# Expert-path and output-store synchronisation: buffer-free waits at chunk boundaries, and a pre-credited semaphore for the output accumulator

A Trainium2 kernel in raw Bass, reviewed for correctness before it was run.

## The reference

~~~python
import numpy as np
import jax
import jax.numpy as jnp
def _softmax(x, axis=-1):
    return jax.nn.softmax(x, axis=axis)
def _gelu(x):
    return jax.nn.gelu(x, approximate=True)
def _silu(x):
    return jax.nn.silu(x)
def _sigmoid(x):
    return jax.nn.sigmoid(x)
def _layernorm(x, axis=-1, eps=1e-05):
    m = jnp.mean(x, axis=axis, keepdims=True)
    v = jnp.var(x, axis=axis, keepdims=True)
    return (x - m) / jnp.sqrt(v + eps)
def _scatter_add(tgt, idx, src, axis=0):
    return tgt.at[idx].add(src)
def _segment_sum(src, seg, n):
    return jax.ops.segment_sum(src, seg, n)
kernel_name = 'mk_flamingo_gated_d1_seqx_r8_66cfca'
def setup_inputs(seed: int=0):
    np.random.seed(seed)
    _w = jnp.asarray
    def _rec_inputs():
        import jax
        import jax.numpy as jnp
        _rk = jax.random.key(seed)
        x = 7.22e-05 + 1 * jax.random.normal(jax.random.fold_in(_rk, 1), (32, 64, 128), jnp.float32)
        _lenS = 64 - jax.random.randint(jax.random.fold_in(_rk, 7), (32,), 0, max(1, 64 // 4) + 1, jnp.int32)
        _lenS2 = 64 - jax.random.randint(jax.random.fold_in(_rk, 8), (32,), 0, max(1, 64 // 4) + 1, jnp.int32)
        _ctx_1024P = jax.random.normal(jax.random.fold_in(_rk, 11), (32, 16, 128), jnp.float32)
        _ctx_1024c = jax.random.dirichlet(jax.random.fold_in(_rk, 511), 0.3 * jnp.ones((16,), jnp.float32), (32, 64))
        _ctx_1024t = jnp.einsum('bsk,bkd->bsd', _ctx_1024c, _ctx_1024P)
        _ctx_1024t = _ctx_1024t * jax.lax.rsqrt(jnp.mean(jnp.square(_ctx_1024t)) + 1e-12) * 0.953939
        ctx_1024 = 4.13588e-05 + 0.999923 * (_ctx_1024t + 0.3 * jax.random.normal(jax.random.fold_in(_rk, 611), (32, 64, 128), jnp.float32))
        _g = jax.random.normal(jax.random.fold_in(_rk, 9001), (2, 1), jnp.float32)
        _g = jnp.sign(_g) * jnp.maximum(jnp.abs(_g), 1.0) + (_g == 0) * 1.0
        g_xattn = _g[0]
        g_ffn = _g[1]
        return (x, ctx_1024, g_xattn, g_ffn)
    x, ctx_1024, g_xattn, g_ffn = _rec_inputs()
    def _L0_xattn_setup():
        import jax, jax.numpy as jnp
        import numpy as np
        D_MODEL = 128
        NHEAD = 16
        HEAD_DIM = D_MODEL // NHEAD
        key = jax.random.key(seed)
        ks = jax.random.split(key, 11)
        B, S, D = (4, 256, D_MODEL)
        scale = 1.0 / np.sqrt(D)
        inp = {'q': jax.random.normal(ks[0], (B, S, D), jnp.float32), 'k': jax.random.normal(ks[1], (B, S, D), jnp.float32), 'v': jax.random.normal(ks[2], (B, S, D), jnp.float32), 'Wq': jax.random.normal(ks[3], (D, D), jnp.float32) * scale, 'bq': jnp.zeros((D,), jnp.float32), 'Wk': jax.random.normal(ks[4], (D, D), jnp.float32) * scale, 'bk': jnp.zeros((D,), jnp.float32), 'Wv': jax.random.normal(ks[5], (D, D), jnp.float32) * scale, 'bv': jnp.zeros((D,), jnp.float32), 'Wo': jax.random.normal(ks[6], (D, D), jnp.float32) * scale, 'bo': jnp.zeros((D,), jnp.float32)}
        return inp
    _L0_xattn_all = _L0_xattn_setup()
    _L0_xattn_in = {k: v for k, v in _L0_xattn_all.items() if k in ('Wq', 'bq', 'Wk', 'bk', 'Wv', 'bv', 'Wo', 'bo')}
    del _L0_xattn_all
    def _L0_ffn_setup():
        import jax, jax.numpy as jnp
        import numpy as np
        NUM_EXPERTS = 8
        TOP_K = 2
        def _swiglu(x, w1, w2, w3):
            return jax.nn.silu(x @ w1) * (x @ w3) @ w2
        key = jax.random.key(seed)
        ks = jax.random.split(key, 9)
        B, S, D, H, E = (1, 128, 128, 128, NUM_EXPERTS)
        std = 0.02
        return {'x': jax.random.normal(ks[0], (B, S, D), jnp.float32), 'router_w': jax.random.normal(ks[1], (D, E), jnp.float32) * std, 'expert_bias': jnp.zeros((E,), jnp.float32), 'w1': jax.random.normal(ks[2], (E, D, H), jnp.float32) * std, 'w2': jax.random.normal(ks[3], (E, H, D), jnp.float32) * std, 'w3': jax.random.normal(ks[4], (E, D, H), jnp.float32) * std, 'sw1': jax.random.normal(ks[5], (D, H), jnp.float32) * std, 'sw2': jax.random.normal(ks[6], (H, D), jnp.float32) * std, 'sw3': jax.random.normal(ks[7], (D, H), jnp.float32) * std}
    _L0_ffn_all = _L0_ffn_setup()
    _L0_ffn_in = {k: v for k, v in _L0_ffn_all.items() if k in ('router_w', 'expert_bias', 'w1', 'w2', 'w3', 'sw1', 'sw2', 'sw3')}
    del _L0_ffn_all
    return {'x': x, 'ctx_1024': ctx_1024, 'g_xattn': g_xattn, 'g_ffn': g_ffn, 'L0_xattn_Wq': _L0_xattn_in['Wq'], 'L0_xattn_bq': _L0_xattn_in['bq'], 'L0_xattn_Wk': _L0_xattn_in['Wk'], 'L0_xattn_bk': _L0_xattn_in['bk'], 'L0_xattn_Wv': _L0_xattn_in['Wv'], 'L0_xattn_bv': _L0_xattn_in['bv'], 'L0_xattn_Wo': _L0_xattn_in['Wo'], 'L0_xattn_bo': _L0_xattn_in['bo'], 'L0_ffn_router_w': _L0_ffn_in['router_w'], 'L0_ffn_expert_bias': _L0_ffn_in['expert_bias'], 'L0_ffn_w1': _L0_ffn_in['w1'], 'L0_ffn_w2': _L0_ffn_in['w2'], 'L0_ffn_w3': _L0_ffn_in['w3'], 'L0_ffn_sw1': _L0_ffn_in['sw1'], 'L0_ffn_sw2': _L0_ffn_in['sw2'], 'L0_ffn_sw3': _L0_ffn_in['sw3']}
def reference(x, ctx_1024, g_xattn, g_ffn, L0_xattn_Wq, L0_xattn_bq, L0_xattn_Wk, L0_xattn_bk, L0_xattn_Wv, L0_xattn_bv, L0_xattn_Wo, L0_xattn_bo, L0_ffn_router_w, L0_ffn_expert_bias, L0_ffn_w1, L0_ffn_w2, L0_ffn_w3, L0_ffn_sw1, L0_ffn_sw2, L0_ffn_sw3):
    import jax
    import jax.numpy as jnp
    def _L0_xattn_ref(q, k, v, Wq, bq, Wk, bk, Wv, bv, Wo, bo):
        import jax, jax.numpy as jnp
        import numpy as np
        D_MODEL = 128
        NHEAD = 16
        HEAD_DIM = D_MODEL // NHEAD
        B, S, D = q.shape
        H, Hd = (NHEAD, HEAD_DIM)
        qh = (q @ Wq.T + bq).reshape(B, S, H, Hd).transpose(0, 2, 1, 3)
        kh = (k @ Wk.T + bk).reshape(B, S, H, Hd).transpose(0, 2, 1, 3)
        vh = (v @ Wv.T + bv).reshape(B, S, H, Hd).transpose(0, 2, 1, 3)
        scores = jnp.einsum('bhqd,bhkd->bhqk', qh, kh) / jnp.sqrt(jnp.float32(Hd))
        attn = jax.nn.softmax(scores, axis=-1)
        out = jnp.einsum('bhqk,bhkd->bhqd', attn, vh)
        out = out.transpose(0, 2, 1, 3).reshape(B, S, D)
        return out @ Wo.T + bo
    def _L0_ffn_ref(x, router_w, expert_bias, w1, w2, w3, sw1, sw2, sw3):
        import jax, jax.numpy as jnp
        import numpy as np
        NUM_EXPERTS = 8
        TOP_K = 2
        def _swiglu(x, w1, w2, w3):
            return jax.nn.silu(x @ w1) * (x @ w3) @ w2
        B, S, D = x.shape
        E, K = (NUM_EXPERTS, TOP_K)
        N = B * S
        x_flat = x.reshape(N, D)
        logits = x_flat @ router_w
        scores = jax.nn.softmax(logits.astype(jnp.float32), axis=-1)
        _, sel = jax.lax.top_k(scores + expert_bias[None, :], K)
        top_scores = jnp.take_along_axis(scores, sel, axis=-1)
        flat_exp = sel.reshape(-1)
        order = jnp.argsort(flat_exp)
        exp_sorted = flat_exp[order]
        routed_input = x_flat[order // K]
        routed_output = jnp.zeros_like(routed_input)
        for e in range(E):
            mask = (exp_sorted == e)[:, None]
            y_e = _swiglu(routed_input, w1[e], w2[e], w3[e])
            routed_output = routed_output + jnp.where(mask, y_e, 0.0)
        unsorted = jnp.zeros((N * K, D), routed_output.dtype).at[order].set(routed_output)
        unsorted = unsorted.reshape(N, K, D)
        out_experts = jnp.einsum('nk,nkd->nd', top_scores, unsorted)
        shared_out = _swiglu(x_flat, sw1, sw2, sw3)
        return (shared_out + out_experts).reshape(B, S, D)
    x = x + jnp.tanh(g_xattn[0]) * _L0_xattn_ref(_layernorm(x, axis=-1), ctx_1024, ctx_1024, L0_xattn_Wq, L0_xattn_bq, L0_xattn_Wk, L0_xattn_bk, L0_xattn_Wv, L0_xattn_bv, L0_xattn_Wo, L0_xattn_bo)
    x = x + jnp.tanh(g_ffn[0]) * _L0_ffn_ref(_layernorm(x, axis=-1), L0_ffn_router_w, L0_ffn_expert_bias, L0_ffn_w1, L0_ffn_w2, L0_ffn_w3, L0_ffn_sw1, L0_ffn_sw2, L0_ffn_sw3)
    return x
_drawn_inputs = setup_inputs
def setup_inputs(seed=0):
    import zlib
    import numpy as np
    out = dict(_drawn_inputs(seed))
    spreads = {'L0_xattn_bq': (0.0, 0.439),
     'L0_xattn_bk': (0.0, 0.8),
     'L0_xattn_bv': (0.0, 0.1),
     'L0_xattn_bo': (0.0, 0.1),
     'L0_ffn_expert_bias': (0.0, 0.8)}
    factors = {'L0_ffn_router_w': 8.0,
     'L0_ffn_w1': 8.0,
     'L0_ffn_w2': 8.0,
     'L0_ffn_w3': 8.0,
     'L0_ffn_sw1': 8.0,
     'L0_ffn_sw2': 8.0,
     'L0_ffn_sw3': 8.0}
    for name, (base, spread) in spreads.items():
        noise = np.random.default_rng([zlib.crc32(name.encode()), seed]).standard_normal(out[name].shape)
        drawn = base * np.exp(spread * noise) if base else spread * noise
        out[name] = jnp.asarray(drawn.astype(out[name].dtype))
    for name, factor in factors.items():
        out[name] = (out[name] * factor).astype(out[name].dtype)
    return out
~~~

## The kernel before

This version passed the check below.

~~~python
from contextlib import ExitStack
import numpy as np
import concourse.bass as bass
from concourse import mybir
F32 = mybir.dt.float32
F32R = mybir.dt.float32r
I32 = mybir.dt.int32
ALU = mybir.AluOpType
ACT = mybir.ActivationFunctionType
AX_X = mybir.AxisListType.X
D = 128
HEADS, HD = 16, 8
SEQ = 64
CHUNK = 512
PAIRS = CHUNK // D
UNITS = 2 * PAIRS
UH = HEADS // 2
QUAD = 32
COLT = D // QUAD
EXPERTS = 8
ALL_E = EXPERTS + 1
EPS = 1e-5
SCALE = float(HD) ** -0.5
RSQRT_SEED = 1597463007.0
NEWTON = 3
C_ID, C_EYE, C_NEG, C_DEN, C_LOW, C_MASK = 0, 128, 160, 288, 352, 416
C_ALL = 418
def constants():
    c = np.zeros((D, C_ALL), np.float32)
    p = np.arange(D)
    c[:, C_ID:C_ID + D] = np.eye(D)
    c[p, C_EYE + p % QUAD] = 1.0
    for b in range(2):
        c[b * SEQ:b * SEQ + QUAD, C_NEG + b * SEQ:C_NEG + (b + 1) * SEQ] = -1.0
    den = c[:, C_DEN:C_DEN + 64].reshape(D, 2, 2, 2, HD)
    for b in range(2):
        for hh in range(2):
            den[b * SEQ:(b + 1) * SEQ, hh, hh, b, :] = 1.0
        c[b * SEQ:(b + 1) * SEQ, C_MASK + b] = 1.0
    low = c[:, C_LOW:C_LOW + 64].reshape(D, EXPERTS, EXPERTS)
    for e in range(EXPERTS):
        low[:, e, :e] = 1.0
    return c
def block_program(nc, x, ctx_t, consts, wq_t, wk_t, wv_t, wo_t, wo_b, cols, bo, gates,
                  router, ebias, w1, w2, w3, sw1, sw2, sw3, out):
    tokens = x.shape[0]
    NCH = tokens // CHUNK
    ctx = ExitStack()
    with ctx:
        def sb(name, shape, dt=F32):
            return ctx.enter_context(nc.sbuf_tensor(name, shape, dt))
        def bank(name):
            return ctx.enter_context(nc.psum_tensor(name, [D, 512], F32))
        def sem(name):
            return ctx.enter_context(nc.semaphore(name))
        cst = sb("cst", [D, C_ALL])
        wq = sb("wq", [D, D])
        wk = sb("wk", [D, D])
        wv = sb("wv", [D, D])
        wo = sb("wo", [D, D])
        wob = sb("wob", [D, 2, 2, D])
        col = sb("col", [D, 3])
        bo_row = sb("bo_row", [D, D])
        gate_in = sb("gate_in", [D, 2])
        rw = sb("rw", [D, EXPERTS])
        eb = sb("eb", [D, EXPERTS])
        W1 = sb("W1", [D, ALL_E, D])
        W2 = sb("W2", [D, ALL_E, D])
        W3 = sb("W3", [D, ALL_E, D])
        negr = sb("negr", [D, D], F32R)
        tg = sb("tg", [D, 2])
        bv_rep = sb("bv_rep", [D, D])
        bias_sum = sb("bias_sum", [D, D])
        bias_row = sb("bias_row", [D, D])
        ident = cst[:, C_ID:C_ID + D]
        eye = cst[:, C_EYE:C_EYE + QUAD]
        low = cst[:, C_LOW:C_LOW + 64]
        xc = sb("xc", [D, PAIRS, D])
        ctxT = sb("ctxT", [D, CHUNK])
        xn = sb("xn", [D, PAIRS, D])
        xnT = sb("xnT", [D, CHUNK])
        qT = sb("qT", [D, CHUNK])
        kT = sb("kT", [D, CHUNK])
        q_blk = sb("q_blk", [D, HEADS, CHUNK])
        v_w = sb("v_w", [D, PAIRS, HEADS, QUAD])
        xres = sb("xres", [D, PAIRS, D])
        m_part = sb("m_part", [D, 16])
        m_other = sb("m_other", [D, 16])
        m_all = sb("m_all", [D, 16])
        m_exp = sb("m_exp", [D, 2, 512], F32R)
        P = sb("P", [D, 2, HEADS, SEQ])
        rden = sb("rden", [D, D])
        U = sb("U", [D, D])
        x2 = sb("x2", [D, PAIRS, D])
        x2n = sb("x2n", [D, PAIRS, D])
        x2nT = sb("x2nT", [D, CHUNK])
        st = [sb(f"st{n}", [D, PAIRS, 6]) for n in range(2)]
        dm = [sb(f"dm{n}", [D, PAIRS]) for n in range(2)]
        sm = [sb(f"sm{n}", [D, PAIRS]) for n in range(2)]
        cv = [sb(f"cv{n}", [D, PAIRS]) for n in range(2)]
        mean = [sb(f"mean{n}", [D, PAIRS]) for n in range(2)]
        neg_half = [sb(f"neg_half{n}", [D, PAIRS]) for n in range(2)]
        var = [sb(f"var{n}", [D, PAIRS]) for n in range(2)]
        half = [sb(f"half{n}", [D, PAIRS]) for n in range(2)]
        rstd = [sb(f"rstd{n}", [D, PAIRS]) for n in range(2)]
        three_halves = sb("three_halves", [D, PAIRS])
        nwt = [sb(f"nwt{n}", [D, PAIRS]) for n in range(2)]
        lg = sb("lg", [D, PAIRS, EXPERTS])
        lmax = sb("lmax", [D, PAIRS])
        lexp = sb("lexp", [D, PAIRS, EXPERTS])
        lsum = sb("lsum", [D, PAIRS])
        score = sb("score", [D, PAIRS, EXPERTS])
        biased = sb("biased", [D, PAIRS, EXPERTS])
        above = sb("above", [D, PAIRS, EXPERTS, EXPERTS])
        level = sb("level", [D, PAIRS, EXPERTS, EXPERTS])
        rank = sb("rank", [D, PAIRS, EXPERTS])
        gate = sb("gate", [D, PAIRS, EXPERTS])
        th = sb("th", [D, CHUNK])
        sl = sb("sl", [D, CHUNK])
        h = sb("h", [D, 2, CHUNK])
        acc = sb("acc", [D, PAIRS, D])
        SC = [bank("SC0"), bank("SC1")]
        AV = bank("AV")
        M0 = bank("M0")
        M1 = bank("M1")
        A1, A3, Y = bank("A1"), bank("A3"), bank("Y")
        base_in = sem("base_in")
        moe_in = sem("moe_in")
        x_in = sem("x_in")
        ctx_in = sem("ctx_in")
        qblk_in = sem("qblk_in")
        out_stored = sem("out_stored")
        set_pool = sem("set_pool")
        three_ready = sem("three_ready")
        set_dve = sem("set_dve")
        tg_ready = sem("tg_ready")
        bias_mm = sem("bias_mm")
        bias_ready = sem("bias_ready")
        ln_step = [sem("ln1_step"), sem("ln2_step")]
        half_done = [sem("half1_done"), sem("half2_done")]
        seeded = [sem("seeded1"), sem("seeded2")]
        newton = [sem("newton1"), sem("newton2")]
        xn_ready = sem("xn_ready")
        xT_mm = sem("xT_mm")
        xT_ready = sem("xT_ready")
        k_mm = sem("k_mm")
        k_ready = sem("k_ready")
        v_mm = sem("v_mm")
        v_ready = sem("v_ready")
        q_mm = sem("q_mm")
        q_ready = sem("q_ready")
        xres_ready = sem("xres_ready")
        s_mm = sem("s_mm")
        part_ready = sem("part_ready")
        other_ready = sem("other_ready")
        m_ready = sem("m_ready")
        mexp_ready = sem("mexp_ready")
        shift_mm = sem("shift_mm")
        p_ready = sem("p_ready")
        av_mm = sem("av_mm")
        rden_ready = sem("rden_ready")
        u_ready = sem("u_ready")
        wo_mm = sem("wo_mm")
        x2_ready = sem("x2_ready")
        x2n_ready = sem("x2n_ready")
        x2T_mm = sem("x2T_mm")
        x2T_ready = sem("x2T_ready")
        rt_mm = sem("rt_mm")
        lg_ready = sem("lg_ready")
        ldiff_ready = sem("ldiff_ready")
        lexp_ready = sem("lexp_ready")
        gate_step = sem("gate_step")
        a1_mm = sem("a1_mm")
        a3_mm = sem("a3_mm")
        th_ready = sem("th_ready")
        sl_ready = sem("sl_ready")
        h_ready = sem("h_ready")
        y_mm = sem("y_mm")
        acc_done = sem("acc_done")
        BASE = 12 * 16
        LN_STEPS = PAIRS + 8
        NEWTON_STEPS = 4 * NEWTON
        GATE_STEPS = 12
        QB = 16 * HEADS
        def wait(eng, s, value):
            if not isinstance(value, int) or value > 0:
                eng.wait_ge(s, value)
        block = ctx.enter_context(nc.Block())
        @block.sync
        def _(sp):
            def load_chunk(n):
                wait(sp, v_mm, n)
                sp.dma_start(ctxT[:], ctx_t[:, bass.ts(n, CHUNK)]).then_inc(ctx_in, 16)
                wait(sp, xn_ready, n)
                wait(sp, xres_ready, n)
                sp.dma_start(xc[:], x[bass.ts(n, CHUNK), :].rearrange("(t p) d -> p t d", p=D))\
                    .then_inc(x_in, 16)
            def spread_q(n):
                sp.wait_ge(q_ready, n + 1)
                for hd in range(HEADS):
                    rows = slice(hd * HD, (hd + 1) * HD)
                    sp.dma_start(q_blk[rows, hd, :], qT[rows, :]).then_inc(qblk_in, 16)
            def store(n):
                sp.wait_ge(acc_done, ALL_E * (n + 1))
                sp.dma_start(out[bass.ts(n, CHUNK), :].rearrange("(t p) d -> p t d", p=D), acc[:])\
                    .then_inc(out_stored, 16)
            load_chunk(0)
            for dst, src in ((cst, consts), (wk, wk_t), (wv, wv_t), (col, cols), (wq, wq_t),
                             (wo, wo_t), (rw, router)):
                sp.dma_start(dst[:], src).then_inc(base_in, 16)
            sp.dma_start(wob[:], wo_b.rearrange("p (a b n) -> p a b n", a=2, b=2)).then_inc(base_in, 16)
            sp.dma_start(bo_row[:], bo.rearrange("(a n) -> a n", a=1).to_broadcast([D, D])).then_inc(base_in, 16)
            sp.dma_start(eb[:], ebias.rearrange("(a n) -> a n", a=1).to_broadcast([D, EXPERTS])).then_inc(base_in, 16)
            for g in range(2):
                sp.dma_start(gate_in[:, g:g + 1], gates[g].rearrange("(a n) -> a n", a=1).to_broadcast([D, 1]))\
                    .then_inc(base_in, 16)
            sp.wait_ge(set_pool, 1)
            spread_q(0)
            load_chunk(1)
            for dst, many, one in ((W1, w1, sw1), (W3, w3, sw3), (W2, w2, sw2)):
                sp.dma_start(dst[:, 0:EXPERTS, :], many.rearrange("e p n -> p e n")).then_inc(moe_in, 16)
                sp.dma_start(dst[:, EXPERTS, :], one).then_inc(moe_in, 16)
            spread_q(1)
            def body(n):
                load_chunk(n + 2)
                spread_q(n + 2)
                store(n)
            with sp.Fori(0, NCH - 2) as n:
                body(n)
            store(NCH - 2)
            store(NCH - 1)
            sp.wait_ge(out_stored, 16 * NCH)
        @block.gpsimd
        def _(pool):
            def spread_max(n, u):
                pool.wait_ge(m_ready, UNITS * n + u + 1)
                wait(pool, shift_mm, UNITS * n + u - 1)
                pool.tensor_tensor(
                    m_exp[:, u % 2, :].rearrange("p (k c) -> p k c", c=QUAD),
                    eye.unsqueeze(1).to_broadcast([D, 16, QUAD]),
                    m_all[:, :].unsqueeze(2).to_broadcast([D, 16, QUAD]), ALU.mult)\
                    .then_inc(mexp_ready, 1)
            def rsqrt_steps(n, k):
                y, v, t, s = rstd[k], neg_half[k], nwt[k], newton[k]
                pool.wait_ge(seeded[k], n + 1)
                at = NEWTON_STEPS * n
                for step in range(NEWTON):
                    wait(pool, s, at)
                    pool.tensor_tensor(t[:], y[:], y[:], ALU.mult).then_inc(s, 1)
                    pool.wait_ge(s, at + 1)
                    pool.tensor_tensor(t[:], t[:], v[:], ALU.mult).then_inc(s, 1)
                    pool.wait_ge(s, at + 2)
                    pool.tensor_tensor(t[:], t[:], three_halves[:], ALU.add).then_inc(s, 1)
                    pool.wait_ge(s, at + 3)
                    pool.tensor_tensor(y[:], y[:], t[:], ALU.mult).then_inc(s, 1)
                    at = at + 4
            def residual(n):
                pool.wait_ge(x_in, 16 * (n + 1))
                wait(pool, x2_ready, PAIRS * n)
                pool.tensor_tensor(xres[:], xc[:], bias_row[:, :].unsqueeze(1).to_broadcast([D, PAIRS, D]),
                                   ALU.add).then_inc(xres_ready, 1)
            def attend(n, project_next):
                for u in range(UNITS):
                    spread_max(n, u)
                    if project_next and u == 5:
                        rsqrt_steps(n + 1, 0)
                if project_next:
                    residual(n + 1)
                rsqrt_steps(n, 1)
            pool.memset(three_halves[:], 1.5).then_inc(three_ready, 1)
            pool.memset(q_blk[:], 0.0).then_inc(set_pool, 1)
            pool.memset(v_w[:], 0.0).then_inc(set_pool, 1)
            pool.wait_ge(three_ready, 1)
            rsqrt_steps(0, 0)
            pool.wait_ge(bias_ready, 2)
            residual(0)
            attend(0, True)
            with pool.Fori(0, NCH - 2) as n:
                attend(n + 1, True)
            attend(NCH - 1, False)
        @block.scalar
        def _(act):
            def keys_out(n):
                act.wait_ge(k_mm, n + 1)
                act.activation(kT[:], M0[:], ACT.Identity, bias=col[:, 1:2]).then_inc(k_ready, 1)
            def xT_out(n):
                act.wait_ge(xT_mm, n + 1)
                act.activation(xnT[:], M0[:], ACT.Copy).then_inc(xT_ready, 1)
            def queries_out(n):
                act.wait_ge(q_mm, n + 1)
                wait(act, qblk_in, QB * n)
                act.activation(qT[:], M0[:], ACT.Identity, bias=col[:, 0:1]).then_inc(q_ready, 1)
            def probs(n, u):
                act.wait_ge(shift_mm, UNITS * n + u + 1)
                if u % 2 == 0:
                    wait(act, av_mm, PAIRS * n + u // 2 - 1)
                half_heads = P[:, (u // 2) % 2, (u % 2) * UH:(u % 2 + 1) * UH, :]
                act.activation(half_heads.rearrange("p a b -> p (a b)"), SC[u % 2][:], ACT.Exp, scale=SCALE)\
                    .then_inc(p_ready, 1)
            def tanh_half(n, e):
                act.wait_ge(a1_mm, ALL_E * n + e + 1)
                act.activation(th[:], A1[:], ACT.Tanh, scale=0.5).then_inc(th_ready, 1)
            def x2T_out(n):
                act.wait_ge(x2T_mm, n + 1)
                act.activation(x2nT[:], M1[:], ACT.Copy).then_inc(x2T_ready, 1)
            def router_exp(n):
                act.wait_ge(ldiff_ready, n + 1)
                act.activation(lexp[:], lg[:], ACT.Exp).then_inc(lexp_ready, 1)
            def project(n):
                keys_out(n)
                xT_out(n)
                queries_out(n)
            def attend(n, m, project_next):
                for u in range(UNITS):
                    if m is not None:
                        tanh_half(m, u)
                    if u:
                        probs(n, u - 1)
                if project_next:
                    keys_out(n + 1)
                probs(n, UNITS - 1)
                if m is not None:
                    tanh_half(m, EXPERTS)
                if project_next:
                    xT_out(n + 1)
                    queries_out(n + 1)
                x2T_out(n)
                router_exp(n)
            act.wait_ge(base_in, BASE)
            act.activation(tg[:], gate_in[:], ACT.Tanh).then_inc(tg_ready, 1)
            project(0)
            attend(0, None, True)
            with act.Fori(0, NCH - 2) as n:
                attend(n + 1, n, True)
            attend(NCH - 1, NCH - 2, False)
            for e in range(ALL_E):
                tanh_half(NCH - 1, e)
        @block.vector
        def _(dve):
            def norm_stats(n, k, src, t):
                dve.bn_stats(st[k][:, t, :], src[:, t, :]).then_inc(ln_step[k], 1)
            def norm_seed(n, k):
                s, at = ln_step[k], LN_STEPS * n + PAIRS
                even, odd = st[k][:, :, 0:3], st[k][:, :, 3:6]
                dve.wait_ge(s, at)
                dve.tensor_tensor(dm[k][:], even[:, :, 1], odd[:, :, 1], ALU.subtract).then_inc(s, 1)
                dve.tensor_tensor(sm[k][:], even[:, :, 1], odd[:, :, 1], ALU.add).then_inc(s, 1)
                dve.tensor_tensor(cv[k][:], even[:, :, 2], odd[:, :, 2], ALU.add).then_inc(s, 1)
                dve.wait_ge(s, at + 1)
                dve.scalar_tensor_tensor(out=dm[k][:], in0=dm[k][:], scalar=0.25, in1=dm[k][:],
                                         op0=ALU.mult, op1=ALU.mult).then_inc(s, 1)
                dve.wait_ge(s, at + 2)
                dve.tensor_scalar(mean[k][:], sm[k][:], 0.5, None, ALU.mult).then_inc(s, 1)
                dve.wait_ge(s, at + 3)
                dve.tensor_scalar(cv[k][:], cv[k][:], 1.0 / D, EPS, ALU.mult, ALU.add).then_inc(s, 1)
                dve.wait_ge(s, at + 6)
                wait(dve, newton[k], NEWTON_STEPS * n)
                dve.tensor_tensor(var[k][:], cv[k][:], dm[k][:], ALU.add).then_inc(s, 1)
                dve.wait_ge(s, at + 7)
                dve.tensor_scalar(neg_half[k][:], var[k][:], -0.5, None, ALU.mult).then_inc(s, 1)
                dve.tensor_scalar(half[k][:].bitcast(I32), var[k][:].bitcast(I32), 1, None,
                                  ALU.logical_shift_right).then_inc(half_done[k], 1)
                dve.wait_ge(half_done[k], n + 1)
                dve.wait_ge(s, at + 8)
                dve.tensor_scalar(rstd[k][:].bitcast(I32), half[k][:].bitcast(I32), -1.0, RSQRT_SEED,
                                  ALU.mult, ALU.add).then_inc(seeded[k], 1)
            def norm_apply(n, k, src, dst, done):
                dve.wait_ge(newton[k], NEWTON_STEPS * (n + 1))
                for t in range(PAIRS):
                    last = dve.tensor_scalar(dst[:, t, :], src[:, t, :], mean[k][:, t:t + 1], rstd[k][:, t:t + 1],
                                             ALU.subtract, ALU.mult)
                last.then_inc(done, 1)
            def x_stats(n):
                dve.wait_ge(x_in, 16 * (n + 1))
                for t in range(PAIRS):
                    norm_stats(n, 0, xc, t)
                norm_seed(n, 0)
            def x_norm(n):
                wait(dve, xT_mm, n)
                norm_apply(n, 0, xc, xn, xn_ready)
            def values_out(n):
                dve.wait_ge(v_mm, n + 1)
                src = M0[:].rearrange("p (k a d) -> p k a d", a=2, d=HD)
                for b in range(2):
                    flat = v_w[:].rearrange("p t (k a) c -> p (t k) (a c)", a=2)
                    for a in range(2):
                        at = a * (QUAD + 2 * HD) + b * HD
                        last = dve.tensor_scalar(flat[:, :, at:at + HD], src[:, :, a, :],
                                                 cst[:, C_MASK + b:C_MASK + b + 1], None, ALU.mult)
                last.then_inc(v_ready, 1)
            def unit_max(n, u):
                at = UNITS * n + u
                dve.wait_ge(s_mm, at + 1)
                wait(dve, m_ready, at)
                dve.tensor_reduce(m_part[:], SC[u % 2][:].rearrange("p (k c) -> p k c", c=QUAD), AX_X, ALU.max,
                                  apply_transpose=True).then_inc(part_ready, 1)
                dve.wait_ge(part_ready, at + 1)
                for b in range(2):
                    last = dve.tensor_copy(m_other[b * SEQ:b * SEQ + QUAD, :],
                                           m_part[b * SEQ + QUAD:(b + 1) * SEQ, :])
                last.then_inc(other_ready, 1)
                dve.wait_ge(other_ready, at + 1)
                wait(dve, mexp_ready, at)
                dve.tensor_tensor(m_all[:], m_part[:], m_other[:], ALU.max).then_inc(m_ready, 1)
            def normalise(n, t):
                at = PAIRS * n + t
                dve.wait_ge(av_mm, at + 1)
                wait(dve, u_ready, at)
                dve.reciprocal(rden[:], AV[:, D:2 * D]).then_inc(rden_ready, 1)
                dve.wait_ge(rden_ready, at + 1)
                wait(dve, wo_mm, at)
                dve.tensor_tensor(U[:], AV[:, 0:D], rden[:], ALU.mult).then_inc(u_ready, 1)
            def residual(n, m, t):
                at = PAIRS * n + t
                dve.wait_ge(wo_mm, at + 1)
                if t == 0:
                    dve.wait_ge(xres_ready, n + 1)
                    wait(dve, x2n_ready, n)
                    if m is not None:
                        dve.wait_ge(acc_done, ALL_E * m + 1)
                dve.scalar_tensor_tensor(out=x2[:, t, :], in0=M1[:, t * D:(t + 1) * D], scalar=tg[:, 0:1],
                                         in1=xres[:, t, :], op0=ALU.mult, op1=ALU.add).then_inc(x2_ready, 1)
                dve.wait_ge(x2_ready, at + 1)
                norm_stats(n, 1, x2, t)
            def gates_of(n):
                s, at = gate_step, GATE_STEPS * n
                k = [0]
                def step(ins):
                    k[0] += 1
                    ins.then_inc(s, 1)
                    dve.wait_ge(s, at + k[0])
                def over(a):
                    return a[:, :].unsqueeze(2).to_broadcast([D, PAIRS, EXPERTS])
                dve.wait_ge(rt_mm, n + 1)
                dve.tensor_copy(lg[:].rearrange("p t e -> p (t e)"), M1[:, 0:PAIRS * EXPERTS]).then_inc(lg_ready, 1)
                dve.wait_ge(lg_ready, n + 1)
                step(dve.tensor_reduce(lmax[:], lg[:], AX_X, ALU.max))
                dve.tensor_tensor(lg[:], lg[:], over(lmax), ALU.subtract).then_inc(ldiff_ready, 1)
                dve.wait_ge(lexp_ready, n + 1)
                step(dve.tensor_reduce(lsum[:], lexp[:], AX_X, ALU.add))
                step(dve.reciprocal(lsum[:], lsum[:]))
                step(dve.tensor_tensor(score[:], lexp[:], over(lsum), ALU.mult))
                step(dve.tensor_tensor(biased[:], score[:], eb[:, :].unsqueeze(1).to_broadcast([D, PAIRS, EXPERTS]),
                                       ALU.add))
                other = biased[:].unsqueeze(2).to_broadcast([D, PAIRS, EXPERTS, EXPERTS])
                pairwise = above[:].rearrange("p t e f -> p (t e) f")
                same = level[:].rearrange("p t e f -> p (t e) f")
                step(dve.tensor_tensor(above[:], other, by_expert(biased), ALU.is_gt))
                step(dve.tensor_tensor(level[:], other, by_expert(biased), ALU.is_ge))
                step(dve.tensor_tensor(level[:].rearrange("p t e f -> p t (e f)"),
                                       level[:].rearrange("p t e f -> p t (e f)"),
                                       low.unsqueeze(1).to_broadcast([D, PAIRS, EXPERTS * EXPERTS]), ALU.mult))
                step(dve.tensor_tensor(pairwise, pairwise, same, ALU.max))
                step(dve.tensor_reduce(rank[:].rearrange("p t e -> p (t e)"), pairwise, AX_X, ALU.add))
                step(dve.scalar_tensor_tensor(out=rank[:], in0=rank[:], scalar=1.5, in1=score[:],
                                              op0=ALU.is_lt, op1=ALU.mult))
                step(dve.tensor_scalar(gate[:], rank[:], tg[:, 1:2], None, ALU.mult))
                assert k[0] == GATE_STEPS
            def by_expert(a):
                return a[:].unsqueeze(3).to_broadcast([D, PAIRS, EXPERTS, EXPERTS])
            def silu(n, e):
                at = ALL_E * n + e
                dve.wait_ge(th_ready, at + 1)
                wait(dve, h_ready, at)
                dve.scalar_tensor_tensor(out=sl[:], in0=th[:], scalar=1.0, in1=A1[:], op0=ALU.add, op1=ALU.mult)\
                    .then_inc(sl_ready, 1)
            def hidden(n, e):
                at = ALL_E * n + e
                dve.wait_ge(a3_mm, at + 1)
                dve.wait_ge(sl_ready, at + 1)
                wait(dve, y_mm, at if e == 0 else at - 1)
                dve.scalar_tensor_tensor(out=h[:, e % 2, :], in0=A3[:], scalar=0.5, in1=sl[:],
                                         op0=ALU.mult, op1=ALU.mult).then_inc(h_ready, 1)
            def accumulate(n, e):
                at = ALL_E * n + e
                dve.wait_ge(y_mm, at + 1)
                if e == 0:
                    wait(dve, out_stored, 16 * n)
                wait(dve, acc_done, at)
                for t in range(PAIRS):
                    weight = gate[:, t, e:e + 1] if e < EXPERTS else tg[:, 1:2]
                    last = dve.scalar_tensor_tensor(out=acc[:, t, :], in0=Y[:, t * D:(t + 1) * D], scalar=weight,
                                                    in1=(acc if e else x2)[:, t, :], op0=ALU.mult, op1=ALU.add)
                last.then_inc(acc_done, 1)
            def attend(n, m, project_next):
                for u in range(UNITS):
                    unit_max(n, u)
                    if m is not None:
                        silu(m, u)
                        hidden(m, u)
                        if u:
                            accumulate(m, u - 1)
                    if project_next and u == 4:
                        x_stats(n + 1)
                    if u % 2 == 0 and u:
                        normalise(n, u // 2 - 1)
                    if u % 2 and u > 1:
                        residual(n, m, u // 2 - 1)
                    if project_next and u == 7:
                        x_norm(n + 1)
                if m is not None:
                    silu(m, EXPERTS)
                    accumulate(m, EXPERTS - 1)
                normalise(n, PAIRS - 1)
                if m is not None:
                    hidden(m, EXPERTS)
                if project_next:
                    values_out(n + 1)
                residual(n, m, PAIRS - 1)
                norm_seed(n, 1)
                wait(dve, x2T_mm, n)
                if m is not None:
                    accumulate(m, EXPERTS)
                norm_apply(n, 1, x2, x2n, x2n_ready)
                gates_of(n)
            dve.memset(m_other[:], 0.0).then_inc(set_dve, 1)
            dve.wait_ge(base_in, BASE)
            dve.tensor_copy(negr[:], cst[:, C_NEG:C_NEG + D]).then_inc(set_dve, 1)
            dve.memset(bv_rep[:], 0.0).then_inc(set_dve, 1)
            dve.wait_ge(set_dve, 3)
            dve.tensor_scalar(bv_rep[:], bv_rep[:], col[:, 2:3], None, ALU.add).then_inc(set_dve, 1)
            x_stats(0)
            dve.wait_ge(bias_mm, 1)
            dve.tensor_tensor(bias_sum[:], M1[:, 0:D], bo_row[:], ALU.add).then_inc(bias_ready, 1)
            dve.wait_ge(bias_ready, 1)
            dve.wait_ge(tg_ready, 1)
            dve.tensor_scalar(bias_row[:], bias_sum[:], tg[:, 0:1], None, ALU.mult).then_inc(bias_ready, 1)
            x_norm(0)
            dve.wait_ge(set_pool, 2)
            values_out(0)
            attend(0, None, True)
            with dve.Fori(0, NCH - 2) as n:
                attend(n + 1, n, True)
            attend(NCH - 1, NCH - 2, False)
            for e in range(ALL_E):
                silu(NCH - 1, e)
                hidden(NCH - 1, e)
                if e:
                    accumulate(NCH - 1, e - 1)
            accumulate(NCH - 1, EXPERTS)
        @block.tensor
        def _(pe):
            def keys(n):
                pe.wait_ge(ctx_in, 16 * (n + 1))
                wait(pe, q_ready, n)
                pe.matmul(M0[:], wk[:], ctxT[:], start=True, stop=True).then_inc(k_mm, 1)
            def values(n):
                pe.wait_ge(k_ready, n + 1)
                for t in range(PAIRS):
                    last = pe.matmul(M0[:, t * D:(t + 1) * D], ctxT[:, t * D:(t + 1) * D], wv[:],
                                     start=True, stop=True)
                last.then_inc(v_mm, 1)
            def turn_x(n):
                pe.wait_ge(v_ready, n + 1)
                pe.wait_ge(xn_ready, n + 1)
                for t in range(PAIRS):
                    last = pe.transpose(M0[:, t * D:(t + 1) * D], xn[:, t, :], ident)
                last.then_inc(xT_mm, 1)
            def queries(n):
                pe.wait_ge(xT_ready, n + 1)
                pe.matmul(M0[:], wq[:], xnT[:], start=True, stop=True).then_inc(q_mm, 1)
            def scores(n, u):
                if u == 0:
                    pe.wait_ge(k_ready, n + 1)
                    pe.wait_ge(qblk_in, QB * (n + 1))
                wait(pe, p_ready, UNITS * n + u - 1)
                t, hs = u // 2, (u % 2) * UH
                for b in range(2):
                    tok = slice(t * D + b * SEQ, t * D + (b + 1) * SEQ)
                    last = pe.matmul(SC[u % 2][b * SEQ:(b + 1) * SEQ, :], kT[:, tok], q_blk[:, hs:hs + UH, tok],
                                     start=True, stop=False, skip_group_check=True)
                last.then_inc(s_mm, 1)
            def shift(n, u):
                pe.wait_ge(mexp_ready, UNITS * n + u + 1)
                pe.matmul(SC[u % 2][:], negr[:], m_exp[:, u % 2, :], start=False, stop=True,
                          skip_group_check=True).then_inc(shift_mm, 1)
            def attention(n, t):
                pe.wait_ge(p_ready, UNITS * n + 2 * t + 2)
                pe.wait_ge(v_ready, n + 1)
                wait(pe, u_ready, PAIRS * n + t)
                for r in range(2):
                    for a in range(2):
                        for j in range(COLT):
                            hd = 4 * j + 2 * r + a
                            pe.matmul(AV[j * QUAD:(j + 1) * QUAD, r * SEQ:(r + 1) * SEQ], v_w[:, t, hd, :],
                                      P[:, t % 2, hd, :], start=(a == 0), stop=(a == 1), skip_group_check=True)
                for a in range(2):
                    for j in range(COLT):
                        den = cst[:, C_DEN + a * QUAD:C_DEN + (a + 1) * QUAD]
                        last = pe.matmul(AV[j * QUAD:(j + 1) * QUAD, D:2 * D], den,
                                         P[:, t % 2, 4 * j + a:4 * j + a + 3:2, :], start=(a == 0), stop=(a == 1),
                                         skip_group_check=True)
                last.then_inc(av_mm, 1)
            def project_out(n, t):
                at = PAIRS * n + t
                pe.wait_ge(u_ready, at + 1)
                if t == 0:
                    wait(pe, lg_ready, n)
                else:
                    pe.wait_ge(x2_ready, at)
                for r in range(2):
                    for b in range(2):
                        last = pe.matmul(M1[b * SEQ:(b + 1) * SEQ, t * D:(t + 1) * D], U[:, r * SEQ:(r + 1) * SEQ],
                                         wob[:, r, b, :], start=(r == 0), stop=(r == 1), skip_group_check=True)
                last.then_inc(wo_mm, 1)
            def turn_x2(n):
                pe.wait_ge(x2n_ready, n + 1)
                for t in range(PAIRS):
                    last = pe.transpose(M1[:, t * D:(t + 1) * D], x2n[:, t, :], ident)
                last.then_inc(x2T_mm, 1)
            def route(n):
                pe.wait_ge(x2T_ready, n + 1)
                for t in range(PAIRS):
                    last = pe.matmul(M1[:, t * EXPERTS:(t + 1) * EXPERTS], x2nT[:, t * D:(t + 1) * D], rw[:],
                                     start=True, stop=True)
                last.then_inc(rt_mm, 1)
            def up1(n, e):
                if e == 0:
                    pe.wait_ge(x2T_ready, n + 1)
                wait(pe, sl_ready, ALL_E * n + e)
                pe.matmul(A1[:], W1[:, e, :], x2nT[:], start=True, stop=True).then_inc(a1_mm, 1)
            def up3(n, e):
                wait(pe, h_ready, ALL_E * n + e)
                pe.matmul(A3[:], W3[:, e, :], x2nT[:], start=True, stop=True).then_inc(a3_mm, 1)
            def down(n, e):
                pe.wait_ge(h_ready, ALL_E * n + e + 1)
                wait(pe, acc_done, ALL_E * n + e)
                for t in range(PAIRS):
                    last = pe.matmul(Y[:, t * D:(t + 1) * D], h[:, e % 2, t * D:(t + 1) * D], W2[:, e, :],
                                     start=True, stop=True)
                last.then_inc(y_mm, 1)
            def attend(n, m, project_next):
                for u in range(UNITS):
                    scores(n, u)
                    if m is not None:
                        up1(m, u)
                    if u:
                        shift(n, u - 1)
                    if m is not None:
                        up3(m, u)
                        if u:
                            down(m, u - 1)
                    if u % 2 == 0 and u:
                        attention(n, u // 2 - 1)
                    if u % 2 and u > 1:
                        project_out(n, u // 2 - 1)
                if project_next:
                    keys(n + 1)
                shift(n, UNITS - 1)
                if m is not None:
                    up1(m, EXPERTS)
                    down(m, EXPERTS - 1)
                attention(n, PAIRS - 1)
                if m is not None:
                    up3(m, EXPERTS)
                if project_next:
                    values(n + 1)
                    turn_x(n + 1)
                project_out(n, PAIRS - 1)
                if project_next:
                    queries(n + 1)
                if m is not None:
                    down(m, EXPERTS)
                turn_x2(n)
                route(n)
            pe.wait_ge(base_in, BASE)
            pe.wait_ge(set_dve, 4)
            pe.matmul(M1[:, 0:D], bv_rep[:], wo[:], start=True, stop=True).then_inc(bias_mm, 1)
            keys(0)
            values(0)
            turn_x(0)
            queries(0)
            pe.wait_ge(bias_ready, 1)
            attend(0, None, True)
            pe.wait_ge(moe_in, 6 * 16)
            with pe.Fori(0, NCH - 2) as n:
                attend(n + 1, n, True)
            attend(NCH - 1, NCH - 2, False)
            for e in range(ALL_E):
                up1(NCH - 1, e)
                up3(NCH - 1, e)
                if e:
                    down(NCH - 1, e - 1)
            down(NCH - 1, EXPERTS)
def kernel(x, ctx_1024, g_xattn, g_ffn, L0_xattn_Wq, L0_xattn_bq, L0_xattn_Wk, L0_xattn_bk, L0_xattn_Wv,
           L0_xattn_bv, L0_xattn_Wo, L0_xattn_bo, L0_ffn_router_w, L0_ffn_expert_bias, L0_ffn_w1, L0_ffn_w2,
           L0_ffn_w3, L0_ffn_sw1, L0_ffn_sw2, L0_ffn_sw3):
    import concourse.bacc as bacc
    from concourse.bass_utils import run_bass_kernel_spmd
    def arr(a):
        return np.ascontiguousarray(np.asarray(a))
    B, S, _ = x.shape
    woT = arr(L0_xattn_Wo).T
    wo_b = np.zeros((COLT, 2, 2, HD, 2, 2, D), woT.dtype)
    by_head = woT.reshape(COLT, 2, 2, HD, D)
    for b in range(2):
        wo_b[:, :, b, :, :, b, :] = by_head.transpose(0, 2, 3, 1, 4)
    ins = {
        "x": arr(x).reshape(B * S, D),
        "ctx_t": arr(arr(ctx_1024).reshape(B * S, D).T),
        "consts": constants(),
        "wq_t": arr(arr(L0_xattn_Wq).T), "wk_t": arr(arr(L0_xattn_Wk).T), "wv_t": arr(arr(L0_xattn_Wv).T),
        "wo_t": arr(woT), "wo_b": wo_b.reshape(D, 4 * D),
        "cols": arr(np.stack([arr(L0_xattn_bq), arr(L0_xattn_bk), arr(L0_xattn_bv)], axis=1)),
        "bo": arr(L0_xattn_bo), "gates": arr(np.stack([arr(g_xattn), arr(g_ffn)])),
        "router": arr(L0_ffn_router_w), "ebias": arr(L0_ffn_expert_bias),
        "w1": arr(L0_ffn_w1), "w2": arr(L0_ffn_w2), "w3": arr(L0_ffn_w3),
        "sw1": arr(L0_ffn_sw1), "sw2": arr(L0_ffn_sw2), "sw3": arr(L0_ffn_sw3),
    }
    nc = bacc.Bacc("TRN2", target_bir_lowering=False, num_devices=1)
    aps = {n: nc.dram_tensor("in_" + n, a.shape, mybir.dt.from_np(a.dtype), kind="ExternalInput").ap()
           for n, a in ins.items()}
    out = nc.dram_tensor("out_y", (B * S, D), F32, kind="ExternalOutput").ap()
    block_program(nc, **aps, out=out)
    r = run_bass_kernel_spmd(nc, [{"in_" + n: a for n, a in ins.items()}], core_ids=[0])
    return r.results[0]["out_y"].reshape(B, S, D)
~~~

## The change

The change thins the waits of the expert pipeline. Where the first expert of a chunk waited for the last expert of the previous chunk, the wait is dropped because waits already made in the previous `attend` imply it. The store semaphore becomes `acc_free`: the sync engine credits it with 16 at the start and each output store adds 16, so every chunk, the first included, takes the accumulator with one uniform wait of `16 * (n + 1)`.

~~~diff
--- before.py
+++ after.py
@@ -128,9 +128,9 @@
         moe_in = sem("moe_in")
         x_in = sem("x_in")
         ctx_in = sem("ctx_in")
         qblk_in = sem("qblk_in")
-        out_stored = sem("out_stored")
+        acc_free = sem("acc_free")
         set_pool = sem("set_pool")
         three_ready = sem("three_ready")
         set_dve = sem("set_dve")
         tg_ready = sem("tg_ready")
@@ -202,9 +202,10 @@
                     sp.dma_start(q_blk[rows, hd, :], qT[rows, :]).then_inc(qblk_in, 16)
             def store(n):
                 sp.wait_ge(acc_done, ALL_E * (n + 1))
                 sp.dma_start(out[bass.ts(n, CHUNK), :].rearrange("(t p) d -> p t d", p=D), acc[:])\
-                    .then_inc(out_stored, 16)
+                    .then_inc(acc_free, 16)
+            sp.sem_inc(acc_free, 16)
             load_chunk(0)
             for dst, src in ((cst, consts), (wk, wk_t), (wv, wv_t), (col, cols), (wq, wq_t),
                              (wo, wo_t), (rw, router)):
                 sp.dma_start(dst[:], src).then_inc(base_in, 16)
@@ -228,9 +229,9 @@
             with sp.Fori(0, NCH - 2) as n:
                 body(n)
             store(NCH - 2)
             store(NCH - 1)
-            sp.wait_ge(out_stored, 16 * NCH)
+            sp.wait_ge(acc_free, 16 * (NCH + 1))
         @block.gpsimd
         def _(pool):
             def spread_max(n, u):
                 pool.wait_ge(m_ready, UNITS * n + u + 1)
@@ -460,24 +461,27 @@
                 return a[:].unsqueeze(3).to_broadcast([D, PAIRS, EXPERTS, EXPERTS])
             def silu(n, e):
                 at = ALL_E * n + e
                 dve.wait_ge(th_ready, at + 1)
-                wait(dve, h_ready, at)
+                if e:
+                    dve.wait_ge(h_ready, at)
                 dve.scalar_tensor_tensor(out=sl[:], in0=th[:], scalar=1.0, in1=A1[:], op0=ALU.add, op1=ALU.mult)\
                     .then_inc(sl_ready, 1)
             def hidden(n, e):
                 at = ALL_E * n + e
                 dve.wait_ge(a3_mm, at + 1)
                 dve.wait_ge(sl_ready, at + 1)
-                wait(dve, y_mm, at if e == 0 else at - 1)
+                if e > 1:
+                    dve.wait_ge(y_mm, at - 1)
                 dve.scalar_tensor_tensor(out=h[:, e % 2, :], in0=A3[:], scalar=0.5, in1=sl[:],
                                          op0=ALU.mult, op1=ALU.mult).then_inc(h_ready, 1)
             def accumulate(n, e):
                 at = ALL_E * n + e
                 dve.wait_ge(y_mm, at + 1)
                 if e == 0:
-                    wait(dve, out_stored, 16 * n)
-                wait(dve, acc_done, at)
+                    dve.wait_ge(acc_free, 16 * (n + 1))
+                else:
+                    dve.wait_ge(acc_done, at)
                 for t in range(PAIRS):
                     weight = gate[:, t, e:e + 1] if e < EXPERTS else tg[:, 1:2]
                     last = dve.scalar_tensor_tensor(out=acc[:, t, :], in0=Y[:, t * D:(t + 1) * D], scalar=weight,
                                                     in1=(acc if e else x2)[:, t, :], op0=ALU.mult, op1=ALU.add)
@@ -616,16 +620,19 @@
                 last.then_inc(rt_mm, 1)
             def up1(n, e):
                 if e == 0:
                     pe.wait_ge(x2T_ready, n + 1)
-                wait(pe, sl_ready, ALL_E * n + e)
+                if e:
+                    pe.wait_ge(sl_ready, ALL_E * n + e)
                 pe.matmul(A1[:], W1[:, e, :], x2nT[:], start=True, stop=True).then_inc(a1_mm, 1)
             def up3(n, e):
-                wait(pe, h_ready, ALL_E * n + e)
+                if e:
+                    pe.wait_ge(h_ready, ALL_E * n + e)
                 pe.matmul(A3[:], W3[:, e, :], x2nT[:], start=True, stop=True).then_inc(a3_mm, 1)
             def down(n, e):
                 pe.wait_ge(h_ready, ALL_E * n + e + 1)
-                wait(pe, acc_done, ALL_E * n + e)
+                if e:
+                    pe.wait_ge(acc_done, ALL_E * n + e)
                 for t in range(PAIRS):
                     last = pe.matmul(Y[:, t * D:(t + 1) * D], h[:, e % 2, t * D:(t + 1) * D], W2[:, e, :],
                                      start=True, stop=True)
                 last.then_inc(y_mm, 1)
~~~

## The check

The check is the build for the chip, then a run in the instruction-level simulator with its race detector on. The run must end, and the outputs must be finite and agree with the reference within bounds. The ways it can end:

A. it passes
B. a data race: two accesses to the same memory (SBUF, PSUM or DRAM) that nothing orders, a PSUM bank conflict among them
C. a semaphore race: a wait that different increments can meet, or an increment or clear that is not ordered with a wait and can change what the wait sees
D. deadlock or hang: instructions wait on each other for ever, whether the build finds the cycle, the simulator stops, or the run times out
E. NaN or inf turns up in an output or on the way
F. wrong values: finite, but they differ from the reference by more than the check allows
G. a read of memory that was never written or still holds another tile's data, or an access out of bounds
H. the build refuses the kernel: no space, an operand or instruction that the hardware rules do not allow, or a check of the builder such as low-precision accumulation
I. the chip stops the program with an error

## The review, before the run

There are 32·64 = 2048 tokens, so `NCH` is 4. The `Fori` loops run two trips, with m = 0 and 1; chunks 2 and 3 are unrolled. Only e = 0 waits, plus the `y_mm` wait at e = 1, were removed, so each needs a replacement path across a chunk boundary.

**`acc_free` counts.** `sp.sem_inc(acc_free, 16)` gives 16, and stores 0 to 3 bring it to 32, 48, 64 and 80. `accumulate(n, 0)` waits for 16, 32, 48 and 64, and the final SP wait is 16·5 = 80. Store n is issued only after `acc_done` ≥ 9(n+1), which needs `accumulate(n, 0)` to have passed its own wait. Store 0 therefore cannot stand in for the initial credit, nor store n for store n−1. SP order is unchanged, so no new cycle of waits arises.

**`acc`.** The DMA of chunk n−1 reads it and `accumulate(n, 0)` overwrites it. `acc_free` ≥ 16(n+1) means that DMA has landed. SP issued it after `sp.wait_ge(acc_done, ALL_E * (n + 1))`, so the write-after-write on `accumulate(n-1, 8)`, formerly covered by `acc_done`, is ordered too.

**`sl`.** `hidden(n-1, 8)` reads it and `silu(n, 0)` rewrites it, both on DVE. Between them `accumulate(n-1, 8)` waits for `y_mm` ≥ 9n. PE's `down(n-1, 8)` reached that count after `h_ready` ≥ 9n, so the read is complete.

**`h`.** Slot 0 was last read by `down(n-1, 8)` and slot 1 by `down(n-1, 7)`. The same `y_mm` ≥ 9n wait covers both before `hidden(n, 0)` and `hidden(n, 1)`. For e ≥ 2 the old `at - 1` wait remains.

**Banks A1 and A3.** `down(n-1, 8)` precedes `turn_x2`, `route` and the next `up1(n, 0)` in PE order, and it waited for `h_ready` ≥ 9n. That covers `hidden(n-1, 8)` reading A3. `hidden` itself waited for `sl_ready` ≥ 9n, and `silu` waited for `th_ready`, so both A1 readers (ACT tanh and DVE silu) are finished.

**Bank Y, the least trusted place.** `accumulate(n-1, 8)` reads Y and `down(n, 0)` overwrites it, now with no `acc_done` wait. DVE runs `accumulate(m, EXPERTS)` before `norm_apply(n, 1, x2, x2n, x2n_ready)`. PE waits for `x2n_ready` in `turn_x2` before the next chunk's experts, and `down(n, 0)` also waits for `h_ready` ≥ 9n+1, which is later still on DVE. The edge rests on a later DVE instruction's completion implying that earlier ones completed, since VectorE is strict FIFO. The passing version already relied on this: only the last of four accumulates increments `acc_done`, yet PE overwrites all four Y slices on it. `keys_out` overwriting `kT` behind `k_mm` is the same argument on PE. No Y bank conflict follows.

**Waits that had to stay.** `residual` keeps `acc_done` ≥ 9m+1 before `x2` is overwritten. `accumulate(m, 8)` keeps `acc_done` ≥ 9m+8, which protects `gate` from `gates_of`. Accumulates with e > 0 keep the read-after-write wait on `acc`.

**First chunk.** At n = 0 the removed waits were on zero, so nothing is lost. The DVE wait for 16 is met at once by SP's first instruction.

**Tail.** `attend(NCH-1, NCH-2, False)` ends with `accumulate(2, 8)`, `norm_apply` and `turn_x2`, so the unrolled last chunk inherits the same orderings.

**Numerics, shapes and reads.** No operand, shape, dtype, table or arithmetic order changed. No new uninitialised read appears.

**Residual risk.** `acc_free` mixes a sequencer increment with DMA increments, and it is nonzero at its first DMA use. The Trainium skill's page "DMA: Bandwidth & Descriptors" advises a dedicated semaphore that starts at 0. Here the credit is ordered before every store, no store can stand in for an earlier one, and all thresholds are whole multiples of 16, so the count stays unambiguous. A builder or detector rule against such mixing, or against `sem_inc` with 16, cannot be excluded from the code.

Chances: A 0.81, B 0.06, C 0.06, D 0.02, E 0.005, F 0.01, G 0.005, H 0.025, I 0.005.

Forecast: A

## The result

The version passed the check.

## Which parts matter

Each of these was run through the same check:

- the change without its part at lines 620 to 627 (from `wait(pe, sl_ready, ALL_E * n + e)`) of the kernel before: passed the check

## Why

The waits that were dropped all sat at a chunk boundary: the e = 0 waits of the expert path that asked for the previous chunk's counts, plus the `y_mm` wait at e = 1, which asked only for 9n. They can go because waits made by the last expert of chunk n−1, or kept at the boundary, already cover them. The e > 0 waits of `silu`, `up1`, `up3` and `down` stay because the code order inside a chunk is different.

**Y.** `down(n, 0)` overwrites what `accumulate(n-1, 8)` read. On DVE, `accumulate(m, EXPERTS)` stands before `norm_apply` of the same `attend`, and so before `hidden(n, 0)` of the next one. `down(n, 0)` still has `pe.wait_ge(h_ready, ALL_E * n + e + 1)`, which asks for 9n+1, a count that only `hidden(n, 0)` supplies. For e = 1 to 7 the order is reversed: DVE runs `hidden(m, u)` before `accumulate(m, u - 1)`, so `h_ready` says nothing about the reader of Y. (At e = 8 `attend` runs `accumulate(m, EXPERTS - 1)` before `hidden(m, EXPERTS)`, but the tail loop has the reversed order there too.) Dropping the `acc_done` wait at e = 1 to 7 as well would have left nothing to keep a matmul from overwriting Y under a DVE read; this is worked out from the code, not run.

**A1 and A3.** `down(n-1, 8)` precedes `up1(n, 0)` and `up3(n, 0)` in PE order and waited for `h_ready` of 9n. `hidden(n-1, 8)` was therefore done with A3. It had waited for `sl_ready`, and `silu` for `th_ready`, so both readers of A1 were done as well. Inside a chunk, for u = 1 to 7, `up1(m, u)` and `up3(m, u)` come before `down(m, u - 1)`, so there the kept waits on `sl_ready` and `h_ready` are needed.

**sl and h.** `accumulate(n-1, 8)` waits for `y_mm` of 9n. That count comes from `down(n-1, 8)`, which is PE's last reader of `h` and itself waited for `hidden(n-1, 8)`, the last reader of `sl`. This covers `silu(n, 0)` and both slots of `h`, hence `hidden` at e = 0 and e = 1.

**acc.** The credit makes `acc_free` 16, and the four stores take it to 32, 48, 64 and 80. `dve.wait_ge(acc_free, 16 * (n + 1))` asks for 16, 32, 48 and 64, so from chunk 1 on, chunk n needs store n−1 to have landed. That store was issued behind `sp.wait_ge(acc_done, ALL_E * (n + 1))`, which also replaces the dropped `acc_done` wait. No store can run early, since each needs the nine accumulates of its own chunk.

Two slips would have broken the counts. With the old `16 * n` beside the new credit, chunk 1 would wait for 16, already met by the credit, and nothing would keep it from overwriting `acc` before store 0 had read it. With `16 * NCH` left at the end, the final wait would be met by the credit and three stores, before the last one landed. Both are worked out from the code; not run.

**What the runs decide.** The whole change passed. It also passed with the three PE waits of `up1`, `up3` and `down` restored, so those removals neither cause nor prevent the pass. No run separates the `acc_free` credit from the DVE removals. The orderings above are read from the code. The pass is consistent with them but does not prove that each named edge is the one the detector used.

## On a chip

The Trainium skill's page "DMA: Bandwidth & Descriptors" says that a DMA semaphore must be 0 at its first DMA use, whereas `acc_free` already holds 16 when the first store is issued; the simulator's pass leaves open what the chip makes of that. The Y bank rests on a later VectorE instruction's completion implying that earlier VectorE reads of PSUM have ended; the page "PSUM — Partial Sum Buffer" calls that queue strict FIFO, but no chip run is shown.

## The review in hindsight

The review forecast A and was right. The deciding step was to list exactly what had been removed ("Only e = 0 waits, plus the `y_mm` wait at e = 1, were removed, so each needs a replacement path across a chunk boundary") and then to find that path for `acc`, `sl`, `h`, A1, A3 and Y. The path for `sl` and `h`, through `y_mm` ≥ 9n, and the path for A1 and A3, through `h_ready` ≥ 9n, both follow from the printed code.

It rightly singled out Y, where the replacement is DVE order followed by `x2n_ready` and `h_ready`, and not a direct count of `accumulate(n-1, 8)`. Its count of `acc_free` to 80, with the remark that store n−1 cannot be stood in for, closed the semaphore question. It also named the nonzero start of that semaphore as the remaining risk, which the simulator accepted.

One thing is thin: it says which waits stay on the DVE side but does not show why the PE waits for e > 0 are needed, which the verdict did not require, since those waits were kept. The order of `hidden(m, u)` before `accumulate(m, u - 1)` would have shown that the guard `if e:` falls in the right place in `down`.

## What to carry to other kernels

When a change drops waits only for the first item of a round, write out for each buffer the last reads and writes of the previous round and the wait, made earlier or kept, that covers them, and check that the remaining items keep theirs if the code order inside a round differs. When a semaphore gets an initial credit, recount every threshold on it, the final one included, and check that no later increment can stand in for an earlier one. A DMA semaphore that starts above zero goes against the skill's DMA page, and a simulator pass does not settle that for the chip.
